# Per-bank handshake between TensorE and VectorE for the auxiliary PSUM jobs (projection, value, row max, row constant), with doubled semaphore counts and a four-part row maximum

A Trainium2 kernel in raw Bass, reviewed for correctness before it was run.

## The reference

~~~python
import numpy as np
import jax
import jax.numpy as jnp
def _softmax(x, axis=-1):
    return jax.nn.softmax(x, axis=axis)
def _gelu(x):
    return jax.nn.gelu(x, approximate=True)
def _silu(x):
    return jax.nn.silu(x)
def _sigmoid(x):
    return jax.nn.sigmoid(x)
def _layernorm(x, axis=-1, eps=1e-05):
    m = jnp.mean(x, axis=axis, keepdims=True)
    v = jnp.var(x, axis=axis, keepdims=True)
    return (x - m) / jnp.sqrt(v + eps)
def _scatter_add(tgt, idx, src, axis=0):
    return tgt.at[idx].add(src)
def _segment_sum(src, seg, n):
    return jax.ops.segment_sum(src, seg, n)
kernel_name = 'mk_adj_preln_d2_adj_r2_4a18cd'
def setup_inputs(seed: int=0):
    np.random.seed(seed)
    _w = jnp.asarray
    def _rec_inputs():
        import jax
        import jax.numpy as jnp
        _gk = jax.random.key(seed)
        x = -0.0005207 + 1.001 * jax.random.normal(jax.random.fold_in(_gk, 1), (2048, 256), jnp.float32)
        _w = (1.0 + jnp.arange(2048, dtype=jnp.float32)) ** (-0.5)
        _w = _w / _w.mean()
        _pij = jnp.clip(0.0078125 * _w[:, None] * _w[None, :], 0.0, 1.0)
        _a = jax.random.uniform(jax.random.fold_in(_gk, 2), (2048, 2048)) < _pij
        _af = _a.astype(jnp.float32)
        adj = _af
        return (x, adj)
    x, adj = _rec_inputs()
    def _L0_gnn_setup():
        import jax, jax.numpy as jnp
        import numpy as np
        N = 2048
        INPUT_DIM = 256
        KEY_DIM = 64
        OUT_DIM = 256
        N_HEADS = 8
        IDENTITY_BIAS = 0.01
        MASK_VAL = 1e+16
        def _xavier(key, shape, gain=np.sqrt(2.0)):
            std = gain * np.sqrt(2.0 / (shape[-2] + shape[-1]))
            return jax.random.normal(key, shape, dtype=jnp.float32) * np.float32(std)
        key = jax.random.key(seed)
        kx, ka, kk, kq, kv, ko = jax.random.split(key, 6)
        node_matrix = jax.random.normal(kx, (N, INPUT_DIM), dtype=jnp.float32)
        adjacency_matrix = jax.random.bernoulli(ka, 0.01, (N, N)).astype(jnp.float32)
        Wks = _xavier(kk, (N_HEADS, INPUT_DIM, KEY_DIM))
        Wqs = _xavier(kq, (N_HEADS, INPUT_DIM, KEY_DIM))
        Wvs = _xavier(kv, (N_HEADS, INPUT_DIM, KEY_DIM))
        Wo = _xavier(ko, (N_HEADS, KEY_DIM, OUT_DIM))
        return {'node_matrix': node_matrix, 'adjacency_matrix': adjacency_matrix, 'Wks': Wks, 'Wqs': Wqs, 'Wvs': Wvs, 'Wo': Wo}
    _L0_gnn_all = _L0_gnn_setup()
    _L0_gnn_in = {k: v for k, v in _L0_gnn_all.items() if k in ('Wks', 'Wqs', 'Wvs', 'Wo')}
    del _L0_gnn_all
    def _L1_gnn_setup():
        import jax, jax.numpy as jnp
        import numpy as np
        EPS = 1e-08
        key = jax.random.key(seed)
        k1, k2, k3, k4 = jax.random.split(key, 4)
        N, IN, OUT = (4096, 256, 256)
        x = jax.random.normal(k1, (N, IN), dtype=jnp.float32)
        adj = jax.random.uniform(k2, (N, N), dtype=jnp.float32)
        W = jax.random.normal(k3, (OUT, IN), dtype=jnp.float32) * (1.0 / np.sqrt(IN))
        b = jax.random.normal(k4, (OUT,), dtype=jnp.float32) * 0.01
        return {'x': x, 'adj': adj, 'W': W, 'b': b}
    _L1_gnn_all = _L1_gnn_setup()
    _L1_gnn_in = {k: v for k, v in _L1_gnn_all.items() if k in ('W', 'b')}
    del _L1_gnn_all
    return {'x': x, 'adj': adj, 'L0_gnn_Wks': _L0_gnn_in['Wks'], 'L0_gnn_Wqs': _L0_gnn_in['Wqs'], 'L0_gnn_Wvs': _L0_gnn_in['Wvs'], 'L0_gnn_Wo': _L0_gnn_in['Wo'], 'L1_gnn_W': _L1_gnn_in['W'], 'L1_gnn_b': _L1_gnn_in['b']}
def reference(x, adj, L0_gnn_Wks, L0_gnn_Wqs, L0_gnn_Wvs, L0_gnn_Wo, L1_gnn_W, L1_gnn_b):
    import jax
    import jax.numpy as jnp
    def _L0_gnn_ref(node_matrix, adjacency_matrix, Wks, Wqs, Wvs, Wo):
        import jax, jax.numpy as jnp
        import numpy as np
        N = 2048
        INPUT_DIM = 256
        KEY_DIM = 64
        OUT_DIM = 256
        N_HEADS = 8
        IDENTITY_BIAS = 0.01
        MASK_VAL = 1e+16
        def _xavier(key, shape, gain=np.sqrt(2.0)):
            std = gain * np.sqrt(2.0 / (shape[-2] + shape[-1]))
            return jax.random.normal(key, shape, dtype=jnp.float32) * np.float32(std)
        n = node_matrix.shape[0]
        kd = Wks.shape[-1]
        eye = jnp.eye(n, dtype=node_matrix.dtype)
        adj = jnp.maximum(adjacency_matrix, eye)
        q = jnp.einsum('nd,hdk->hnk', node_matrix, Wqs)
        k = jnp.einsum('nd,hdk->hnk', node_matrix, Wks)
        v = jnp.einsum('nd,hdk->hnk', node_matrix, Wvs)
        scores = jnp.einsum('hqk,hmk->hqm', q, k) * kd ** (-0.5)
        scores = scores + IDENTITY_BIAS * eye - MASK_VAL * (1.0 - adj)
        att = jax.nn.softmax(scores, axis=-1)
        return jnp.einsum('hqm,hmk,hko->qo', att, v, Wo)
    def _L1_gnn_ref(x, adj, W, b):
        import jax, jax.numpy as jnp
        import numpy as np
        EPS = 1e-08
        deg = adj.sum(axis=1)
        dis = (deg + EPS) ** (-0.5)
        a_norm = dis[:, None] * adj * dis[None, :]
        h = a_norm @ x
        return h @ W.T + b
    h = jnp.maximum(_layernorm(x, axis=-1), 0.0)
    x = x + _L0_gnn_ref(h, adj, L0_gnn_Wks, L0_gnn_Wqs, L0_gnn_Wvs, L0_gnn_Wo)
    h = jnp.maximum(_layernorm(x, axis=-1), 0.0)
    x = x + _L1_gnn_ref(h, adj, L1_gnn_W, L1_gnn_b)
    return x
_drawn_inputs = setup_inputs
def setup_inputs(seed=0):
    import zlib
    import numpy as np
    out = dict(_drawn_inputs(seed))
    spreads = {}
    factors = {'L1_gnn_b': 8.0}
    for name, (base, spread) in spreads.items():
        noise = np.random.default_rng([zlib.crc32(name.encode()), seed]).standard_normal(out[name].shape)
        drawn = base * np.exp(spread * noise) if base else spread * noise
        out[name] = jnp.asarray(drawn.astype(out[name].dtype))
    for name, factor in factors.items():
        out[name] = (out[name] * factor).astype(out[name].dtype)
    return out
~~~

## The kernel before

This version passed the check below.

Parts that the change does not touch are left out, as marked.

~~~python
import concourse.bass as bass
from concourse import mybir
from contextlib import ExitStack
LAG = 3
LAG_BUFS = 4
LEAD = 3
PIECES = (1.3, 1.3, 0.65, 0.65)
AHEAD = (1.3, 7.8, 14.3, 20.8)
SPACING = 0.99
def place_jobs(jobs, steps):
    places, at = [], 0.0
    for _ in range(steps):
        for piece in PIECES:
            at += piece
            places.append(at)
    rest = (at - AHEAD[-1] - 3.0) / (len(jobs) - len(AHEAD)) * SPACING
    out, p = [[] for _ in places], 0
    for n, job in enumerate(jobs):
        want = AHEAD[n] if n < len(AHEAD) else AHEAD[-1] + 3.0 + (n - len(AHEAD)) * rest
        while places[p] < want - 1e-6:
            p += 1
        out[p].append(job)
# ... lines 23 to 34 left out
def adj_preln_kernel(nc, x, adj, Wks, Wqs, Wvs, Wo, W1, b1, out):
# ... lines 36 to 38 left out
    ALU = mybir.AluOpType
    ACT = mybir.ActivationFunctionType
    N, D = x.shape
    H, _, KD = Wqs.shape
    P = 128
    NT = N // P
    KT = D // P
    HK = H * KD
    CT = HK // P
    QB = 512
    NB = N // QB
    TB = QB // P
    MP = NT // 2
    ST = NB * MP
    HALF = 1024
    LN_EPS, DEG_EPS = 1e-5, 1e-8
    BIG = float(2 ** 53)
    MASK_STEP, DIAG_EPS = mask_constants()
    WS = 64.0
    VW = 2 * KD + 1
    JOBS = aux_jobs(NB, TB, N // HALF)
    NJ = len(JOBS) + 1
    POS = {job: i for i, job in enumerate(JOBS)}
    CROW_LAST = ("crow", NB // 2 - 1)
    PERIOD = JOBS[:LEAD] + [CROW_LAST] + JOBS[LEAD:]
    def job(h, kind, i):
        if (kind, i) == CROW_LAST:
            return (h + 1) * NJ + (LEAD - 1 if not (isinstance(h, int) and h == H - 1) else -1)
# ... lines 67 to 91 left out
    mask_dram = nc.dram_tensor("mask_rows", (NT, P, N), bf16, kind="Internal").ap()
    ctx = ExitStack()
    with ctx:
        def sb(name, shape, dt):
            return ctx.enter_context(nc.sbuf_tensor(name, shape, dt))
        def pb(name, shape, dt):
            return ctx.enter_context(nc.psum_tensor(name, shape, dt))
        def sem(name):
            return ctx.enter_context(nc.semaphore(name))
        mask_T = sb("mask_T", [P, NT, N], bf16)
        mask_row = sb("mask_row", [P, 2, N], bf16)
        packs = sb("packs", [P, 2, 4, N], fp16)
        split_hi = sb("split_hi", [P, HALF], fp16)
        split_lo = sb("split_lo", [P, HALF], fp16)
        values = sb("values", [P, 2, NT, VW], fp16)
        hT = sb("hT", [P, 2, KT, N], fp16)
        wqk = sb("wqk", [P, 2, KT, H, 2 * KD], fp16)
        wv = sb("wv", [P, 2, KT, HK], fp16)
        work = sb("work", [P, 6 * 1024], fp32)
        heads_out = sb("heads_out", [P, NT, HK], fp32)
        junk = sb("junk", [P, HALF], bf16)
        id32 = sb("id32", [P, P], fp32)
        id16 = sb("id16", [P, P], fp16)
        idb = sb("idb", [P, P], bf16)
        mask_id = sb("mask_id", [P, P], fp16)
        diag_floor = sb("diag_floor", [P, P], bf16)
        cmax = sb("cmax", [P, 2, NT, 2], fp32)
        c16 = sb("c16", [P, 2, NT], fp16)
        o_lo = sb("o_lo", [P, TB, KD], fp32)
        o_sum = sb("o_sum", [P, TB, KD], fp32)
        o_rec = sb("o_rec", [P, TB], fp32)
        stats = sb("stats", [P, NT, 6], fp32)
        mv = sb("mv", [P, NT, 2], fp32)
        ve = sb("ve", [P, NT], fp32)
        root = sb("root", [P, NT], fp32)
        rstd = sb("rstd", [P, NT], fp32)
# ... lines 128 to 132 left out
        adj_diag = sb("adj_diag", [P, NT], fp32)
        def kA(p): return packs[:, p, 0, :]
        def kB(p): return packs[:, p, 1, :]
        def qA(p): return packs[:, p, 2, :]
        def qB(p): return packs[:, p, 3, :]
        def prob(s): return work[:, 1024 * (s % 2):1024 * (s % 2) + 1024]
        def prob_hi(s): return work[:, 2048 + 512 * (s % LAG_BUFS):2560 + 512 * (s % LAG_BUFS)].bitcast(fp16)
# ... lines 140 to 143 left out
        NA = 3
# ... lines 145 to 147 left out
        NM = 6
        mask_packs = packs[:, 1, :, :].bitcast(bf16)
        def mask_buf(t):
            return mask_packs[:, t % NM, :] if t % NM < 4 else mask_row[:, t % NM - 4, :]
        def masks_stored(eng):
            for i in range(NM):
                eng.wait_ge(mask_stored[i], 16 * len(range(i, NT, NM)))
        late = wqk[:, :, :, :, :].rearrange("p a t h c -> p (a t h c)").bitcast(fp32)
        wo = late[:, 0:CT * D].rearrange("p (c d) -> p c d", d=D)
# ... lines 157 to 231 left out
        NC = 5
        @block.sync
        def _(sp):
            for i in range(4):
                part = slice(i * NT // 4, (i + 1) * NT // 4)
                sp.dma_start(x_in[:, part, :], x_rows[:, part, :]).then_inc(x_parts[i], 16)
            for t in range(KT):
                for src, c in ((Wqs, 0), (Wks, KD)):
                    sp.dma_start(wqk_in[:, t, :, c:c + KD],
                                 src[:, t * P:(t + 1) * P, :].rearrange("h p k -> p h k")).then_inc(w_loaded, 16)
                sp.dma_start(wv_in[:, t, :].rearrange("p (h k) -> p h k", h=H),
                             Wvs[:, t * P:(t + 1) * P, :].rearrange("h p k -> p h k")).then_inc(w_loaded, 16)
            def store_mask(t):
                sp.wait_ge(mask_built, t + 1)
                sp.dma_start(mask_dram[t], mask_buf(t)[:, :]).then_inc(mask_stored[t % NM], 16)
            for t in range(NT):
                if t >= NA:
                    sp.wait_ge(mask_raw, t - NA + 1)
                sp.dma_start(rows_in[:, t % NA, :], adj_rows[t]).then_inc(rows_loaded[t % NA], 16)
                if t >= NA:
                    store_mask(t - NA)
            for t in range(NT - NA, NT):
                store_mask(t)
            masks_stored(sp)
            sp.wait_ge(maskT_filled, NT)
            sp.wait_ge(aux_done, job(0, "max", 2 * NT - 1) + 1)
            def mask_rows(h):
                for t in range(NT):
                    if t >= 2:
                        sp.wait_ge(aux_done, job(h, "max", 2 * t - 3) + 1)
                    elif not (isinstance(h, int) and h == 1):
                        sp.wait_ge(aux_done, job(h - 1, "max", 2 * (NT + t) - 3) + 1)
                    sp.dma_start(mask_row[:, t % 2, :], mask_dram[t]).then_inc(mask_loaded[t % 2], 16)
            mask_rows(1)
            with sp.Fori(0, (H - 2) // 2) as i:
                mask_rows(2 * i + 2)
                mask_rows(2 * i + 3)
            sp.wait_ge(scores_ready, (H - 1) * ST)
            sp.dma_start(x2, x_rows).then_inc(x_again, 16)
            sp.wait_ge(aux_done, job(H - 1, "max", 0) + 1)
            sp.dma_start(wo, Wo.rearrange("h k d -> (h k) d").rearrange("(c p) d -> p c d", p=P))\
                .then_inc(late_loaded, 16)
            sp.dma_start(w1_in, W1.rearrange("(t p) d -> p t d", p=P)).then_inc(late_loaded, 16)
            sp.dma_start(bias, b1.rearrange("(a d) -> a d", a=1).to_broadcast([P, D])).then_inc(late_loaded, 16)
            for t in range(NT):
                sp.wait_ge(y_ready, t + 1)
                sp.dma_start(out_rows[:, t, :], x2[:, t, :]).then_inc(out_stored, 16)
            sp.wait_ge(out_stored, 16 * NT)
        @block.gpsimd
        def _(pool):
            g = nc.gpsimd
            g.memset(id32[:, :], 0.0).then_inc(order_pool, 1)
            g.memset(diag_floor[:, :], -BIG).then_inc(order_pool, 1)
            pool.wait_ge(order_pool, 2)
            g.affine_select(out=id32[:, :], in_=id32[:, :], compare_op=ALU.not_equal, fill=1.0,
                            base=0, pattern=[[-1, P]], channel_multiplier=1).then_inc(consts, 1)
            g.affine_select(out=diag_floor[:, :], in_=diag_floor[:, :], compare_op=ALU.not_equal,
                            fill=DIAG_EPS, base=0, pattern=[[-1, P]], channel_multiplier=1).then_inc(consts, 1)
            pool.wait_ge(consts, 2)
            g.tensor_copy(id16[:, :], id32[:, :]).then_inc(consts, 1)
            g.tensor_copy(idb[:, :], id32[:, :]).then_inc(consts, 1)
            g.tensor_scalar(mask_id[:, :], id32[:, :], MASK_STEP, None, ALU.mult).then_inc(consts, 1)
            def low_parts(h):
                for s in range(ST):
                    if pool_step(s):
                        pool.wait_ge(hi_done, h * ST + s + 1)
                        g.tensor_tensor(prob_lo(s), prob(s), prob_hi(s), ALU.subtract).then_inc(lo_pool, 1)
            masks_stored(pool)
            pool.wait_ge(maskT_filled, NT)
            pool.wait_ge(aux_done, job(0, "max", 2 * NT - 1) + 1)
            g.memset(packs[64:65, 1, 1, :], -1.0).then_inc(order_pool, 1)
            pool.wait_ge(order_pool, 3)
            low_parts(0)
            with pool.Fori(0, (H - 2) // 2) as i:
                low_parts(2 * i + 1)
                low_parts(2 * i + 2)
            low_parts(H - 1)
            pool.wait_ge(late_loaded, 48)
            for b in range(NB):
                pool.wait_ge(g_norm, b + 1)
                rows = x2[:, b * TB:(b + 1) * TB, :]
                g.tensor_tensor(rows, rows, bias.rearrange("p (o d) -> p o d", o=1).to_broadcast([P, TB, D]),
                                ALU.add).then_inc(x2b_ready, 1)
        @block.scalar
        def _(act):
            a = nc.scalar
            for half in range(2):
                cols = slice(half * NT // 2, (half + 1) * NT // 2)
                act.wait_ge(var_ready, half + 1)
                a.activation(root[:, cols], ve[:, cols], ACT.Sqrt).then_inc(root_ready, 1)
            def raw_mask(t):
                act.wait_ge(rows_loaded[t % NA], 16 * (t // NA + 1))
                if t >= NM:
                    act.wait_ge(mask_stored[t % NM], 16 * (t // NM))
                    act.wait_ge(maskT_filled, t - NM + 1)
                    act.wait_ge(aux_done, job(0, "max", 2 * (t - NM) + 1) + 1)
                a.activation(mask_buf(t)[:, :], rows_in[:, t % NA, :], ACT.Copy, scale=BIG, bias=-BIG,
                             accum_out=deg[:, t:t + 1]).then_inc(mask_raw, 1)
            def keep_mask_T(t):
                act.wait_ge(maskT_filled, t + 1)
                a.activation(mask_T[:, 0:MP, t * P:(t + 1) * P],
                             sc_bf(t)[:, 0:HALF].rearrange("p (m q) -> p m q", q=P), ACT.Copy).then_inc(maskT_act, 1)
            for t in range(NT):
                if t % 8 == 0:
                    act.wait_ge(rstd_ready, t // 8 + 1)
                last = a.activation(h_in[:, t, :], x_in[:, t, :], ACT.Relu,
                                    bias=shift[:, t:t + 1], scale=rstd[:, t:t + 1])
                if t % 8 == 7:
                    last.then_inc(norm_done, 1)
            for g in range(2 * KT):
                half, t = g // KT, g % KT
                act.wait_ge(tr_done, g + 1)
                a.activation(hT[:, 0, t, half * HALF:(half + 1) * HALF], group_ps(g), ACT.Copy).then_inc(tr_hi, 1)
                if g == KT - 1:
                    raw_mask(0)
# ... lines 347 to 351 left out
            def probabilities(h, first):
                for s in range(ST):
                    n = h * ST + s
                    act.wait_ge(scores_ready, n + 1)
                    if not first or s >= 2:
                        ps = s - 2 if s >= 2 else s - 2 + ST
                        dve_n, pool_n = lo_count(h if s >= 2 else h - 1, ps)
                        if pool_step(ps):
                            act.wait_ge(lo_pool, pool_n)
                        else:
                            act.wait_ge(lo_dve, dve_n)
                    a.activation(prob(s), sc_flat(s), ACT.Exp).then_inc(exp_done, 1)
                    if not first or s >= LAG_BUFS:
                        act.wait_ge(pv_done, n - LAG_BUFS + 1)
                    act.wait_ge(exp_done, n + 1)
                    a.activation(prob_hi(s), prob(s), ACT.Copy).then_inc(hi_done, 1)
            probabilities(0, True)
# ... lines 369 to 371 left out
            probabilities(H - 1, False)
            act.wait_ge(var_ready, 3)
            a.activation(deg_root[:, :], dis[:, :], ACT.Sqrt).then_inc(root_ready, 1)
            act.wait_ge(pv_done, H * ST)
            act.wait_ge(w1_tr, 1)
            a.activation(w1T.rearrange("p a b -> p (a b)"), scores_ps[0][:, 1, :], ACT.Copy).then_inc(w1_used, 1)
            for t in range(NT):
                act.wait_ge(ot_filled, t + 1)
                if t >= 2:
                    act.wait_ge(wo_done, t - 1)
                a.activation(ot_sb(t), scores_ps[t % 2][:, 0, :], ACT.Copy).then_inc(ot_ready, 1)
                if t % TB == TB - 1:
                    b = t // TB
                    act.wait_ge(var_ready, 4 + b)
                    a.activation(root[:, b * TB:t + 1], ve[:, b * TB:t + 1], ACT.Sqrt).then_inc(root_ready, 1)
                if t % TB == 2 and t > TB or t == NT - 1:
                    for b in ([t // TB - 1] if t < NT - 1 else [NB - 1]):
                        act.wait_ge(rstd_ready, 3 + b)
                        if b >= 2:
                            act.wait_ge(g_ready, b - 1)
                        for u in range(TB):
                            k = b * TB + u
                            last = a.activation(g_f(b)[:, u * D:(u + 1) * D], x2[:, k, :], ACT.Relu,
                                                bias=shift[:, k:k + 1], scale=rstd[:, k:k + 1])
                        last.then_inc(g_norm, 1)
                        act.wait_ge(g_norm, b + 1)
                        a.activation(g_split[:, b * TB:(b + 1) * TB, 0, :],
                                     g_f(b).rearrange("p (t d) -> p t d", d=D), ACT.Copy).then_inc(g_hi, 1)
            for b in range(NB):
                act.wait_ge(agg_done, b + 1)
                if b < 2:
                    act.wait_ge(g_ready, NB)
                else:
                    act.wait_ge(y_done, TB * (b - 1))
                a.activation(agg_sb(b), sc_flat(b), ACT.Copy).then_inc(agg_ready, 1)
        @block.vector
        def _(dve):
            v = nc.vector
            chain = {"base": 0, "n": 0}
            def link(ins):
                chain["n"] += 1
                return ins.then_inc(order_dve, 1)
            def settle():
                dve.wait_ge(order_dve, chain["base"] + chain["n"])
            def newton_rsqrt(y, r, value, w):
# ... lines 417 to 429 left out
            for half in range(2):
                cols = slice(half * NT // 2, (half + 1) * NT // 2)
                for t in range(half * NT // 2, (half + 1) * NT // 2):
                    if t % (NT // 4) == 0:
                        dve.wait_ge(x_parts[t // (NT // 4)], 16)
                    link(v.bn_stats(stats[:, t, :], x_in[:, t, :]))
                settle()
                for t in range(half * NT // 2, (half + 1) * NT // 2):
                    link(v.bn_aggr(mv[:, t, :], stats[:, t, :]))
                settle()
                v.tensor_scalar(ve[:, cols], mv[:, cols, 1], LN_EPS, None, ALU.add).then_inc(var_ready, 1)
                dve.wait_ge(root_ready, half + 1)
                newton_rsqrt(rstd[:, cols], root[:, cols], ve[:, cols], newton[:, cols])
                v.scalar_tensor_tensor(out=shift[:, cols], in0=mv[:, cols, 0], scalar=-1.0, in1=rstd[:, cols],
                                       op0=ALU.mult, op1=ALU.mult).then_inc(rstd_ready, 1)
            dve.wait_ge(w_loaded, 16 * 3 * KT)
            for src, dst, q in ((wqk_in[:, :, :, 0:KD], wqk[:, :, :, :, 0:KD], True),
                                (wqk_in[:, :, :, KD:2 * KD], wqk[:, :, :, :, KD:2 * KD], False),
                                (wv_in, wv[:, :, :, :], False)):
                scale = WS * KD ** -0.5 if q else WS
                for t in range(KT):
                    link(v.tensor_scalar(dst[:, 0, t], src[:, t], scale, None, ALU.mult))
                    settle()
                    link(v.scalar_tensor_tensor(out=dst[:, 1, t], in0=src[:, t], scalar=scale, in1=dst[:, 0, t],
                                                op0=ALU.mult, op1=ALU.subtract))
            settle()
            dve.sem_inc(w_split, 1)
            for g in range(2 * KT):
                half, t = g // KT, g % KT
                cols = slice(half * HALF, (half + 1) * HALF)
                dve.wait_ge(tr_hi, g + 1)
                v.tensor_tensor(hT[:, 1, t, cols], group_ps(g), hT[:, 0, t, cols], ALU.subtract).then_inc(tr_used, 1)
            def drain(h, kind, i, par, in_loop, masks_here=False):
                n = job(h, kind, i)
                if kind == "proj":
                    dve.wait_ge(aux_ready, n + 1)
                    link(v.tensor_scalar(split_hi[:, :], aux_flat, 1.0 / WS, None, ALU.mult))
                    settle()
                    ins = v.scalar_tensor_tensor(out=split_lo[:, :], in0=aux_flat, scalar=1.0 / WS,
                                                 in1=split_hi[:, :], op0=ALU.mult, op1=ALU.subtract)
                    ins.then_inc(aux_done, 1)
                    cols = slice(i * HALF, (i + 1) * HALF)
                    dve.wait_ge(aux_done, n + 1)
                    if in_loop and i == 0 and not (isinstance(h, int) and h == 1):
                        dve.wait_ge(scores_ready, (h - 1) * ST)
                    v.tensor_copy(kA(par)[0:64, cols], split_hi[64:128, :])
                    v.tensor_copy(kA(par)[64:128, cols], split_hi[64:128, :])
                    v.tensor_copy(qA(par)[0:64, cols], split_hi[0:64, :])
                    v.tensor_copy(qA(par)[64:128, cols], split_lo[0:64, :])
                    v.tensor_copy(qB(par)[0:64, cols], split_hi[0:64, :])
                    v.tensor_copy(kB(par)[0:64, cols], split_lo[64:128, :]).then_inc(packs_ready, 1)
                    dve.wait_ge(packs_ready, 2 * h + i + 1)
                elif kind == "value":
                    vals = values[:, par, :, :]
                    src = aux_flat.rearrange("p (m k) -> p m k", k=KD)
                    if in_loop and not (isinstance(h, int) and h == 1):
                        dve.wait_ge(pv_done, (h - 1) * ST)
                    dve.wait_ge(aux_ready, n + 1)
                    link(v.tensor_scalar(vals[:, :, KD:2 * KD], src, 1.0 / WS, None, ALU.mult))
                    settle()
                    v.scalar_tensor_tensor(out=vals[:, :, 0:KD], in0=src, scalar=1.0 / WS,
                                           in1=vals[:, :, KD:2 * KD], op0=ALU.mult, op1=ALU.subtract)\
                        .then_inc(aux_done, 1)
                elif kind == "max":
                    t, half = i // 2, i % 2
                    if not masks_here and half == 0:
                        dve.wait_ge(mask_loaded[t % 2], 16 * ((h - 1) * (NT // 2) + t // 2 + 1))
                    dve.wait_ge(aux_ready, n + 1)
                    if in_loop:
                        dve.sem_inc(max_begun, 1)
                    rows = mask_buf(t)[:, :] if masks_here else mask_row[:, t % 2, :]
                    v.tensor_tensor_reduce(out=junk[:, :], in0=aux_flat,
                                           in1=rows[:, half * HALF:(half + 1) * HALF],
                                           scale=1.0, scalar=-3e38, op0=ALU.add, op1=ALU.max,
                                           accum_out=cmax[:, par, t, half:half + 1]).then_inc(aux_done, 1)
                    if i % (4 * TB) == 4 * TB - 1:
                        tiles = slice(i // (4 * TB) * 2 * TB, (i // (4 * TB) + 1) * 2 * TB)
                        dve.wait_ge(aux_done, n + 1)
                        v.tensor_tensor(c16[:, par, tiles], cmax[:, par, tiles, 0], cmax[:, par, tiles, 1],
                                        ALU.max).then_inc(c_ready, 1)
                else:
                    dve.wait_ge(aux_ready, n + 1)
                    v.tensor_copy(qB(par)[64:65, i * HALF:(i + 1) * HALF], aux_flat[0:1, :]).then_inc(aux_done, 1)
            dve.wait_ge(consts, NC)
            def finish_mask(t):
                blk = mask_buf(t)[:, t * P:(t + 1) * P]
                dve.wait_ge(mask_raw, t + 1)
                if t >= 1:
                    dve.wait_ge(mask_built, t)
                link(v.tensor_tensor_reduce(out=o_sum[:, 0:P // KD, :].rearrange("p t k -> p (t k)"), in0=blk,
                                            in1=id32[:, :], scale=1.0, scalar=0.0, op0=ALU.mult, op1=ALU.add,
                                            accum_out=adj_diag[:, t:t + 1]))
                settle()
                v.tensor_tensor(blk, blk, diag_floor[:, :], ALU.max).then_inc(mask_built, 1)
            def keep_mask_T(t):
                dve.wait_ge(maskT_filled, t + 1)
                v.tensor_copy(mask_T[:, MP:NT, t * P:(t + 1) * P],
                              sc_bf(t)[:, HALF:2 * HALF].rearrange("p (m q) -> p m q", q=P)).then_inc(maskT_dve, 1)
            finish_mask(0)
            for t, (kind, i) in enumerate(JOBS[0:3]):
# ... lines 530 to 533 left out
            for t in range(3, NT + 1):
# ... lines 535 to 537 left out
                for kind, i in before:
                    drain(0, kind, i, 0, False, masks_here=True)
                keep_mask_T(t - 1)
                for kind, i in after:
                    drain(0, kind, i, 0, False, masks_here=True)
            masks_stored(dve)
            def evacuate(h, b):
                settle()
                link(v.reciprocal(o_rec[:, :], acc[:, :, 2 * KD]))
                link(v.tensor_copy(o_lo[:, :, :], acc[:, :, 0:KD]))
                settle()
                v.tensor_tensor(o_sum[:, :, :], acc[:, :, KD:2 * KD], o_lo[:, :, :], ALU.add).then_inc(acc_used, 1)
                dve.wait_ge(acc_used, NB * h + b + 1)
                link(v.tensor_tensor(heads_out[:, b * TB:(b + 1) * TB, bass.ds(h * KD, KD)], o_sum[:, :, :],
                                     o_rec[:, :].rearrange("p (t o) -> p t o", o=1).to_broadcast([P, TB, KD]),
                                     ALU.mult))
            LINKS = 3 * NB + 3
            links0 = chain["n"]
            def period(h, par, first, last):
                if not first:
                    chain["base"], chain["n"] = LINKS * h + (links0 - 3), 0
                def low(hh, st):
                    if not pool_step(st):
                        dve.wait_ge(hi_done, hh * ST + st + 1)
                        v.tensor_tensor(prob_lo(st), prob(st), prob_hi(st), ALU.subtract).then_inc(lo_dve, 1)
                def drains(slot):
                    for kind, i in at_slot[slot]:
                        if (kind, i) == CROW_LAST:
                            drain(h, kind, i, par, True)
                        elif not last:
                            drain(h + 1, kind, i, 1 - par, True)
                for s in range(ST):
                    drains(4 * s)
# ... lines 571 to 577 left out
                    if s == LAG - 1 and not first:
                        dve.wait_ge(pv_done, h * ST)
                        evacuate(h - 1, NB - 1)
                    drains(4 * s + 3)
                low(h, ST - 1)
                if not last:
                    want = LINKS - (3 if first else 0)
                    assert chain["n"] - (links0 if first else 0) == want, (chain["n"], want)
            period(0, 0, True, False)
            with dve.Fori(0, (H - 2) // 2) as i:
                period(2 * i + 1, 1, False, False)
# ... lines 589 to 603 left out
            for t in range(NT):
                blk = mask_T[:, t, t * P:(t + 1) * P]
                v.scalar_tensor_tensor(out=blk, in0=idb[:, :], scalar=adj_diag[:, t:t + 1], in1=blk,
                                       op0=ALU.mult, op1=ALU.add).then_inc(adjT_ready, 1)
            dve.wait_ge(root_ready, 3)
            link(v.tensor_copy(ve[:, :], dis[:, :]))
# ... lines 610 to 612 left out
            for t in range(NT):
# ... lines 614 to 620 left out
                if t % TB == TB - 1:
# ... lines 622 to 635 left out
                    dve.sem_inc(rstd_ready, 1)
                if t % TB == TB - 1 and t >= 2 * TB - 1 or t == NT - 1:
                    for b in ([t // TB - 1] + ([NB - 1] if t == NT - 1 else [])):
                        dve.wait_ge(g_hi, b + 1)
                        v.tensor_tensor(g_split[:, b * TB:(b + 1) * TB, 1, :],
                                        g_f(b).rearrange("p (t d) -> p t d", d=D),
                                        g_split[:, b * TB:(b + 1) * TB, 0, :], ALU.subtract).then_inc(g_ready, 1)
            link(v.tensor_scalar(dis[:, :], dis[:, :], 4.0, None, ALU.mult))
            settle()
            dve.wait_ge(x2b_ready, NB)
            for t in range(NT):
                dve.wait_ge(y_done, t + 1)
                v.scalar_tensor_tensor(out=x2[:, t, :], in0=acc_ps[:, t % 2, 0:D], scalar=dis[:, t:t + 1],
                                       in1=x2[:, t, :], op0=ALU.mult, op1=ALU.add).then_inc(y_ready, 1)
        @block.tensor
        def _(pe):
            m = nc.tensor
            pe.wait_ge(consts, NC)
            for g in range(2 * KT):
                half, t = g // KT, g % KT
                if t == 0:
                    pe.wait_ge(norm_done, half + 1)
                for u in range(8):
                    last = m.transpose(group_ps(g)[:, u * P:(u + 1) * P], h_in[:, half * 8 + u, t * P:(t + 1) * P],
                                       id32[:, :])
                last.then_inc(tr_done, 1)
            pe.wait_ge(w_split, 1)
            pe.wait_ge(tr_used, 2 * KT)
            TERMS = ((0, 0), (1, 0), (0, 1))
            def fill(h, kind, i, par, in_loop):
                n = job(h, kind, i)
                if kind == "max" and i == 0:
                    pe.wait_ge(packs_ready, 2 * h + 2)
                if kind == "crow":
                    pe.wait_ge(c_ready, NB // 2 * h + i + 1)
                if in_loop or n >= 1:
                    pe.wait_ge(aux_done, n)
                if kind == "proj":
                    if in_loop:
                        pe.sem_inc(proj_begun, 1)
                    for c in range(2):
                        cols = slice(i * HALF + c * QB, i * HALF + (c + 1) * QB)
                        steps = [(t, wp, hp) for t in range(KT) for wp, hp in TERMS]
                        for k, (t, wp, hp) in enumerate(steps):
                            weights = wqk[:, wp, t, :, :].rearrange("p h c -> p (h c)")
                            last = m.matmul(aux_ps[:, c, :], weights[:, bass.ds(h * 2 * KD, 2 * KD)],
                                            hT[:, hp, t, cols], start=(k == 0), stop=(k == len(steps) - 1))
                elif kind == "value":
                    for u in range(NT):
                        steps = [(t, wp, hp) for t in range(KT) for wp, hp in TERMS]
                        for k, (t, wp, hp) in enumerate(steps):
                            last = m.matmul(aux_flat[:, u * KD:(u + 1) * KD], hT[:, hp, t, u * P:(u + 1) * P],
                                            wv[:, wp, t, bass.ds(h * KD, KD)],
                                            start=(k == 0), stop=(k == len(steps) - 1))
                elif kind == "max":
                    t, half = i // 2, i % 2
                    for c in range(2):
                        k0 = half * HALF + c * QB
                        last = m.matmul(aux_ps[:, c, :], qA(par)[:, t * P:(t + 1) * P], kA(par)[:, k0:k0 + QB],
                                        start=True, stop=True)
                else:
                    for u in range(2 * TB):
                        t = i * 2 * TB + u
                        last = m.matmul(aux_flat[0:1, u * P:(u + 1) * P], c16[:, par, t:t + 1],
                                        id16[:, :], start=True, stop=True)
                last.then_inc(aux_ready, 1)
            def transpose_mask(t):
                pe.wait_ge(mask_built, t + 1)
                if t >= 2:
                    pe.wait_ge(maskT_act, t - 1)
                    pe.wait_ge(maskT_dve, t - 1)
                for u in range(NT):
                    last = m.transpose(sc_bf(t)[:, u * P:(u + 1) * P], mask_buf(t)[:, u * P:(u + 1) * P],
                                       idb[:, :])
                last.then_inc(maskT_filled, 1)
# ... lines 711 to 717 left out
                if t < NT:
                    transpose_mask(t)
                for kind, i in after:
                    fill(0, kind, i, 0, False)
            pe.wait_ge(maskT_act, NT)
            pe.wait_ge(maskT_dve, NT)
            def scores(h, s, par, first, a):
                b, pair = s // MP, s % MP
                if s % (2 * MP) == 0 and a == 0:
                    pe.wait_ge(aux_done, job(h, "crow", b // 2) + 1)
                if a == 0 and (not first or s >= 2):
                    pe.wait_ge(exp_done, h * ST + s - 1)
                q = slice(b * QB, (b + 1) * QB)
                t = 2 * pair + a
                k = slice(t * P, (t + 1) * P)
                dst = scores_ps[s % 2][:, a, :]
                m.matmul(dst, kA(par)[:, k], qA(par)[:, q], start=True, stop=False)
                m.matmul(dst, kB(par)[0:65, k], qB(par)[0:65, q], start=False, stop=False)
                last = m.matmul(dst, mask_id[:, :], mask_T[:, t, q], start=False, stop=True)
                if a == 1:
                    last.then_inc(scores_ready, 1)
            def weigh(h, s, par, first, a):
                b, pair = s // MP, s % MP
                dve_n, pool_n = lo_count(h, s)
# ... lines 742 to 745 left out
                if pair == 0 and a == 0 and not (first and b == 0):
                    pe.wait_ge(acc_used, NB * h + b)
                t = 2 * pair + a
                for u in range(TB):
                    cols = slice(a * QB + u * P, a * QB + (u + 1) * P)
                    m.matmul(acc[:, u, 0:VW], prob_hi(s)[:, cols], values[:, par, t, :],
                             start=(t == 0 and u % 2 == 0), stop=False, skip_group_check=True)
                    last = m.matmul(acc[:, u, KD:VW], prob_lo(s)[:, cols], values[:, par, t, KD:VW],
                                    start=False, stop=(t == NT - 1), skip_group_check=True)
                if a == 1:
                    last.then_inc(pv_done, 1)
            def period(h, par, first, last):
                def fills(slot):
                    for kind, i in at_slot[slot]:
# ... lines 760 to 807 left out
            pe.wait_ge(adjT_ready, NT)
            pe.wait_ge(g_ready, NB)
            def aggregate(b):
                if b >= 2:
# ... lines 812 to 849 left out
_INS = ['x', 'adj', 'L0_gnn_Wks', 'L0_gnn_Wqs', 'L0_gnn_Wvs', 'L0_gnn_Wo', 'L1_gnn_W', 'L1_gnn_b']
_OUTS = [((2048, 256), 'float32')]
def kernel(**inputs):
# ... lines 853 to 858 left out
    for name in _INS:
        a = _np.ascontiguousarray(inputs[name])
        arrays[f"in_{name}_dram"] = a
        args.append(nc.dram_tensor(f"in_{name}_dram", a.shape, _mybir.dt.from_np(a.dtype), kind="ExternalInput").ap())
    for i, (shape, dtype) in enumerate(_OUTS):
        dt = _mybir.dt.from_np(_np.dtype(dtype))
        args.append(nc.dram_tensor(f"out_{i}_dram", shape, dt, kind="ExternalOutput").ap())
# ... lines 866 to 870 left out
~~~

## The change

The auxiliary PSUM tile spans two banks, and the old version handed it over whole, so TensorE could not refill it until VectorE had drained both. The change makes `aux_ready` and `aux_done` count banks, two per job. Projection and max jobs then pass each 512-column bank on its own, and TensorE can refill bank 0 while VectorE still reads bank 1. Value and crow jobs keep the whole-tile handover and add 2 at once. The row maximum becomes four partial maxima in `cmax`, combined by one `tensor_reduce`.

~~~diff
--- before.py
+++ after.py
@@ -114,9 +114,9 @@
         id16 = sb("id16", [P, P], fp16)
         idb = sb("idb", [P, P], bf16)
         mask_id = sb("mask_id", [P, P], fp16)
         diag_floor = sb("diag_floor", [P, P], bf16)
-        cmax = sb("cmax", [P, 2, NT, 2], fp32)
+        cmax = sb("cmax", [P, 2, NT, N // QB], fp32)
         c16 = sb("c16", [P, 2, NT], fp16)
         o_lo = sb("o_lo", [P, TB, KD], fp32)
         o_sum = sb("o_sum", [P, TB, KD], fp32)
         o_rec = sb("o_rec", [P, TB], fp32)
@@ -253,23 +253,23 @@
             for t in range(NT - NA, NT):
                 store_mask(t)
             masks_stored(sp)
             sp.wait_ge(maskT_filled, NT)
-            sp.wait_ge(aux_done, job(0, "max", 2 * NT - 1) + 1)
+            sp.wait_ge(aux_done, 2 * job(0, "max", 2 * NT - 1) + 2)
             def mask_rows(h):
                 for t in range(NT):
                     if t >= 2:
-                        sp.wait_ge(aux_done, job(h, "max", 2 * t - 3) + 1)
+                        sp.wait_ge(aux_done, 2 * job(h, "max", 2 * t - 3) + 2)
                     elif not (isinstance(h, int) and h == 1):
-                        sp.wait_ge(aux_done, job(h - 1, "max", 2 * (NT + t) - 3) + 1)
+                        sp.wait_ge(aux_done, 2 * job(h - 1, "max", 2 * (NT + t) - 3) + 2)
                     sp.dma_start(mask_row[:, t % 2, :], mask_dram[t]).then_inc(mask_loaded[t % 2], 16)
             mask_rows(1)
             with sp.Fori(0, (H - 2) // 2) as i:
                 mask_rows(2 * i + 2)
                 mask_rows(2 * i + 3)
             sp.wait_ge(scores_ready, (H - 1) * ST)
             sp.dma_start(x2, x_rows).then_inc(x_again, 16)
-            sp.wait_ge(aux_done, job(H - 1, "max", 0) + 1)
+            sp.wait_ge(aux_done, 2 * job(H - 1, "max", 0) + 2)
             sp.dma_start(wo, Wo.rearrange("h k d -> (h k) d").rearrange("(c p) d -> p c d", p=P))\
                 .then_inc(late_loaded, 16)
             sp.dma_start(w1_in, W1.rearrange("(t p) d -> p t d", p=P)).then_inc(late_loaded, 16)
             sp.dma_start(bias, b1.rearrange("(a d) -> a d", a=1).to_broadcast([P, D])).then_inc(late_loaded, 16)
@@ -297,9 +297,9 @@
                         pool.wait_ge(hi_done, h * ST + s + 1)
                         g.tensor_tensor(prob_lo(s), prob(s), prob_hi(s), ALU.subtract).then_inc(lo_pool, 1)
             masks_stored(pool)
             pool.wait_ge(maskT_filled, NT)
-            pool.wait_ge(aux_done, job(0, "max", 2 * NT - 1) + 1)
+            pool.wait_ge(aux_done, 2 * job(0, "max", 2 * NT - 1) + 2)
             g.memset(packs[64:65, 1, 1, :], -1.0).then_inc(order_pool, 1)
             pool.wait_ge(order_pool, 3)
             low_parts(0)
             with pool.Fori(0, (H - 2) // 2) as i:
@@ -323,9 +323,9 @@
                 act.wait_ge(rows_loaded[t % NA], 16 * (t // NA + 1))
                 if t >= NM:
                     act.wait_ge(mask_stored[t % NM], 16 * (t // NM))
                     act.wait_ge(maskT_filled, t - NM + 1)
-                    act.wait_ge(aux_done, job(0, "max", 2 * (t - NM) + 1) + 1)
+                    act.wait_ge(aux_done, 2 * job(0, "max", 2 * (t - NM) + 1) + 2)
                 a.activation(mask_buf(t)[:, :], rows_in[:, t % NA, :], ACT.Copy, scale=BIG, bias=-BIG,
                              accum_out=deg[:, t:t + 1]).then_inc(mask_raw, 1)
             def keep_mask_T(t):
                 act.wait_ge(maskT_filled, t + 1)
@@ -461,16 +461,18 @@
                 v.tensor_tensor(hT[:, 1, t, cols], group_ps(g), hT[:, 0, t, cols], ALU.subtract).then_inc(tr_used, 1)
             def drain(h, kind, i, par, in_loop, masks_here=False):
                 n = job(h, kind, i)
                 if kind == "proj":
-                    dve.wait_ge(aux_ready, n + 1)
-                    link(v.tensor_scalar(split_hi[:, :], aux_flat, 1.0 / WS, None, ALU.mult))
-                    settle()
-                    ins = v.scalar_tensor_tensor(out=split_lo[:, :], in0=aux_flat, scalar=1.0 / WS,
-                                                 in1=split_hi[:, :], op0=ALU.mult, op1=ALU.subtract)
-                    ins.then_inc(aux_done, 1)
+                    for c in range(2):
+                        part = slice(c * QB, (c + 1) * QB)
+                        dve.wait_ge(aux_ready, 2 * n + 1 + c)
+                        link(v.tensor_scalar(split_hi[:, part], aux_ps[:, c, :], 1.0 / WS, None, ALU.mult))
+                        settle()
+                        v.scalar_tensor_tensor(out=split_lo[:, part], in0=aux_ps[:, c, :], scalar=1.0 / WS,
+                                               in1=split_hi[:, part], op0=ALU.mult, op1=ALU.subtract)\
+                            .then_inc(aux_done, 1)
                     cols = slice(i * HALF, (i + 1) * HALF)
-                    dve.wait_ge(aux_done, n + 1)
+                    dve.wait_ge(aux_done, 2 * n + 2)
                     if in_loop and i == 0 and not (isinstance(h, int) and h == 1):
                         dve.wait_ge(scores_ready, (h - 1) * ST)
                     v.tensor_copy(kA(par)[0:64, cols], split_hi[64:128, :])
                     v.tensor_copy(kA(par)[64:128, cols], split_hi[64:128, :])
@@ -483,34 +485,36 @@
                     vals = values[:, par, :, :]
                     src = aux_flat.rearrange("p (m k) -> p m k", k=KD)
                     if in_loop and not (isinstance(h, int) and h == 1):
                         dve.wait_ge(pv_done, (h - 1) * ST)
-                    dve.wait_ge(aux_ready, n + 1)
+                    dve.wait_ge(aux_ready, 2 * n + 2)
                     link(v.tensor_scalar(vals[:, :, KD:2 * KD], src, 1.0 / WS, None, ALU.mult))
                     settle()
                     v.scalar_tensor_tensor(out=vals[:, :, 0:KD], in0=src, scalar=1.0 / WS,
                                            in1=vals[:, :, KD:2 * KD], op0=ALU.mult, op1=ALU.subtract)\
-                        .then_inc(aux_done, 1)
+                        .then_inc(aux_done, 2)
                 elif kind == "max":
                     t, half = i // 2, i % 2
                     if not masks_here and half == 0:
                         dve.wait_ge(mask_loaded[t % 2], 16 * ((h - 1) * (NT // 2) + t // 2 + 1))
-                    dve.wait_ge(aux_ready, n + 1)
-                    if in_loop:
-                        dve.sem_inc(max_begun, 1)
                     rows = mask_buf(t)[:, :] if masks_here else mask_row[:, t % 2, :]
-                    v.tensor_tensor_reduce(out=junk[:, :], in0=aux_flat,
-                                           in1=rows[:, half * HALF:(half + 1) * HALF],
-                                           scale=1.0, scalar=-3e38, op0=ALU.add, op1=ALU.max,
-                                           accum_out=cmax[:, par, t, half:half + 1]).then_inc(aux_done, 1)
+                    for c in range(2):
+                        quarter = 2 * half + c
+                        dve.wait_ge(aux_ready, 2 * n + 1 + c)
+                        if in_loop:
+                            dve.sem_inc(max_begun, 1)
+                        v.tensor_tensor_reduce(out=junk[:, c * QB:(c + 1) * QB], in0=aux_ps[:, c, :],
+                                               in1=rows[:, quarter * QB:(quarter + 1) * QB],
+                                               scale=1.0, scalar=-3e38, op0=ALU.add, op1=ALU.max,
+                                               accum_out=cmax[:, par, t, quarter:quarter + 1]).then_inc(aux_done, 1)
                     if i % (4 * TB) == 4 * TB - 1:
                         tiles = slice(i // (4 * TB) * 2 * TB, (i // (4 * TB) + 1) * 2 * TB)
-                        dve.wait_ge(aux_done, n + 1)
-                        v.tensor_tensor(c16[:, par, tiles], cmax[:, par, tiles, 0], cmax[:, par, tiles, 1],
-                                        ALU.max).then_inc(c_ready, 1)
+                        dve.wait_ge(aux_done, 2 * n + 2)
+                        v.tensor_reduce(out=c16[:, par, tiles], in_=cmax[:, par, tiles, :],
+                                        axis=mybir.AxisListType.X, op=ALU.max).then_inc(c_ready, 1)
                 else:
-                    dve.wait_ge(aux_ready, n + 1)
-                    v.tensor_copy(qB(par)[64:65, i * HALF:(i + 1) * HALF], aux_flat[0:1, :]).then_inc(aux_done, 1)
+                    dve.wait_ge(aux_ready, 2 * n + 2)
+                    v.tensor_copy(qB(par)[64:65, i * HALF:(i + 1) * HALF], aux_flat[0:1, :]).then_inc(aux_done, 2)
             dve.wait_ge(consts, NC)
             def finish_mask(t):
                 blk = mask_buf(t)[:, t * P:(t + 1) * P]
                 dve.wait_ge(mask_raw, t + 1)
@@ -550,9 +554,9 @@
                 dve.wait_ge(acc_used, NB * h + b + 1)
                 link(v.tensor_tensor(heads_out[:, b * TB:(b + 1) * TB, bass.ds(h * KD, KD)], o_sum[:, :, :],
                                      o_rec[:, :].rearrange("p (t o) -> p t o", o=1).to_broadcast([P, TB, KD]),
                                      ALU.mult))
-            LINKS = 3 * NB + 3
+            LINKS = 3 * NB + 5
             links0 = chain["n"]
             def period(h, par, first, last):
                 if not first:
                     chain["base"], chain["n"] = LINKS * h + (links0 - 3), 0
@@ -667,39 +671,46 @@
                 if kind == "max" and i == 0:
                     pe.wait_ge(packs_ready, 2 * h + 2)
                 if kind == "crow":
                     pe.wait_ge(c_ready, NB // 2 * h + i + 1)
-                if in_loop or n >= 1:
-                    pe.wait_ge(aux_done, n)
+                def bank(c):
+                    if in_loop or n >= 1:
+                        pe.wait_ge(aux_done, 2 * n - 1 + c)
                 if kind == "proj":
-                    if in_loop:
-                        pe.sem_inc(proj_begun, 1)
                     for c in range(2):
+                        bank(c)
+                        if in_loop:
+                            pe.sem_inc(proj_begun, 1)
                         cols = slice(i * HALF + c * QB, i * HALF + (c + 1) * QB)
                         steps = [(t, wp, hp) for t in range(KT) for wp, hp in TERMS]
                         for k, (t, wp, hp) in enumerate(steps):
                             weights = wqk[:, wp, t, :, :].rearrange("p h c -> p (h c)")
                             last = m.matmul(aux_ps[:, c, :], weights[:, bass.ds(h * 2 * KD, 2 * KD)],
                                             hT[:, hp, t, cols], start=(k == 0), stop=(k == len(steps) - 1))
+                        last.then_inc(aux_ready, 1)
                 elif kind == "value":
+                    bank(1)
                     for u in range(NT):
                         steps = [(t, wp, hp) for t in range(KT) for wp, hp in TERMS]
                         for k, (t, wp, hp) in enumerate(steps):
                             last = m.matmul(aux_flat[:, u * KD:(u + 1) * KD], hT[:, hp, t, u * P:(u + 1) * P],
                                             wv[:, wp, t, bass.ds(h * KD, KD)],
                                             start=(k == 0), stop=(k == len(steps) - 1))
+                    last.then_inc(aux_ready, 2)
                 elif kind == "max":
                     t, half = i // 2, i % 2
                     for c in range(2):
                         k0 = half * HALF + c * QB
-                        last = m.matmul(aux_ps[:, c, :], qA(par)[:, t * P:(t + 1) * P], kA(par)[:, k0:k0 + QB],
-                                        start=True, stop=True)
+                        bank(c)
+                        m.matmul(aux_ps[:, c, :], qA(par)[:, t * P:(t + 1) * P], kA(par)[:, k0:k0 + QB],
+                                 start=True, stop=True).then_inc(aux_ready, 1)
                 else:
+                    bank(1)
                     for u in range(2 * TB):
                         t = i * 2 * TB + u
                         last = m.matmul(aux_flat[0:1, u * P:(u + 1) * P], c16[:, par, t:t + 1],
                                         id16[:, :], start=True, stop=True)
-                last.then_inc(aux_ready, 1)
+                    last.then_inc(aux_ready, 2)
             def transpose_mask(t):
                 pe.wait_ge(mask_built, t + 1)
                 if t >= 2:
                     pe.wait_ge(maskT_act, t - 1)
@@ -723,9 +734,9 @@
             pe.wait_ge(maskT_dve, NT)
             def scores(h, s, par, first, a):
                 b, pair = s // MP, s % MP
                 if s % (2 * MP) == 0 and a == 0:
-                    pe.wait_ge(aux_done, job(h, "crow", b // 2) + 1)
+                    pe.wait_ge(aux_done, 2 * job(h, "crow", b // 2) + 2)
                 if a == 0 and (not first or s >= 2):
                     pe.wait_ge(exp_done, h * ST + s - 1)
                 q = slice(b * QB, (b + 1) * QB)
                 t = 2 * pair + a
~~~

## The check

The check is the build for the chip, then a run in the instruction-level simulator with its race detector on. The run must end, and the outputs must be finite and agree with the reference within bounds. The ways it can end:

A. it passes
B. a data race: two accesses to the same memory (SBUF, PSUM or DRAM) that nothing orders, a PSUM bank conflict among them
C. a semaphore race: a wait that different increments can meet, or an increment or clear that is not ordered with a wait and can change what the wait sees
D. deadlock or hang: instructions wait on each other for ever, whether the build finds the cycle, the simulator stops, or the run times out
E. NaN or inf turns up in an output or on the way
F. wrong values: finite, but they differ from the reference by more than the check allows
G. a read of memory that was never written or still holds another tile's data, or an access out of bounds
H. the build refuses the kernel: no space, an operand or instruction that the hardware rules do not allow, or a check of the builder such as low-precision accumulation
I. the chip stops the program with an error

## The review, before the run

**Bank handshake.** After jobs 0..n-1, `aux_done` stands at 2n. `bank(c)` waits for `2 * n - 1 + c`.
- Bank 0 needs the previous job's first drain (2n-1), and bank 1 needs its second (2n).
- If the previous job was value or crow, the count jumps from 2n-2 to 2n, so the odd threshold is met only once both banks are free.
- Value and crow call `bank(1)`, which demands the full 2n before either bank is written.
- On the VectorE side, `2 * n + 1 + c` and `2 * n + 2` match one or two increments of `aux_ready`.
- In the projection drain, `settle()` puts the `tensor_scalar` before the subtraction that increments `aux_done`, so both reads of a bank precede its release.

`aux_ps[:, c, :]` is 512 fp32, exactly one 2 KiB bank. Overlapped write and read therefore fall in different banks, which the PSUM page of the Trainium skill allows.

**Remote waits.** Every visible old `job + 1` became `2 * job + 2`: SP `mask_rows` and the late weights, Pool's memset of row 64, ACT `raw_mask`, and PE `scores`. Each still means the whole job is drained, so mask reloads cannot overtake the second quarter's read.

**Job numbering.** With 36 entries in `JOBS` plus the late crow, NJ is 37. The last crow of head 7 is job 295 and waits for 590, which is 2 × 295 earlier increments.

**Same-engine hazards.**
- `junk` is split by `c`. The next write to half 0 follows TTR → `aux_done` 2n+1 → `bank(0)` → matmul → `aux_ready` 2n+3.
- The two halves of one job are disjoint, as are their `cmax` quarters.
- `split_hi` and `split_lo` parts are disjoint. The pack copies wait for `2 * n + 2`, and the next projection follows the `packs_ready` wait.
- Two `aux_done` increments can now be in flight on VectorE. The passing version already relied on in-order increments from one engine, as in `tr_done` and `y_ready`.

**Link count.** Two projections give 4 links, value 1, and four evacuations 12, for a total of 17 = `3 * NB + 5`. The first period lacks one evacuation and has 14 = LINKS - 3. The base `LINKS * h + (links0 - 3)` still holds, and the assert passes.

**`proj_begun` and `max_begun`.** Both now count twice per job. No visible wait reads them. Each increment follows a wait directly, and the new code keeps that order for each bank. They fire at dispatch, ahead of the matmul or reduction that follows, so they could not protect that instruction's data anyway.

**Deadlock.** The wait for bank 1 equals the old wait and the wait for bank 0 is weaker. Nothing waits for a later point in program order than before.

**Indices and values.** `quarter * QB` equals `half * HALF + c * QB`, matching `k0`. All four `cmax` quarters are written before a reduce over eight tiles. The maximum of four fp32 values rounded once to fp16 is the same value as before.

**Space.** `cmax` grows from 256 to 512 bytes per partition. The visible tensors, plus about five `[P, NT]` ones in the omitted lines, come to about 212,180 bytes. The SBUF page of the Trainium skill gives about 208 KiB usable, 212,992 bytes. It fits, with under 1 KiB spare.

**Least trusted.** Two forms new to this file could be refused at build.
- `.then_inc(aux_done, 2)` and `.then_inc(aux_ready, 2)` sit on compute instructions. The overview page of the Trainium skill lists compute semaphores as incrementing by 1, and every visible compute increment before was 1. The argument is general, and a larger step has an ordinary meaning for a `wait_ge`.
- `v.tensor_reduce(out=c16...)` writes fp16. A low-precision check could object, but a maximum accumulates no rounding error.

Neither is enough to outweigh a handshake that closes everywhere it can be traced.

Chances: A 0.71, B 0.04, C 0.03, D 0.03, E 0.01, F 0.03, G 0.01, H 0.13, I 0.01.

Forecast: A

## The result

The version passed the check.

## Which parts matter

Each of these was run through the same check:

- the change without its part at lines 327 to 487 (from `act.wait_ge(aux_done, job(0, "max", 2 * (t - NM) + 1) + 1)`) of the kernel before: was refused by the build ("AssertionError: (88, 14) /   line 875, in kernel: adj_preln_kernel(nc, *args) /   line 407, in adj_preln_kernel: @block.vector")
- the change without its part at lines 492 to 554 (from `.then_inc(aux_done, 1)`) of the kernel before: was refused by the build ("AssertionError: (92, 12) /   line 875, in kernel: adj_preln_kernel(nc, *args) /   line 407, in adj_preln_kernel: @block.vector")
- the change without its part at lines 694 to 727 (from `last = m.matmul(aux_ps[:, c, :], qA(par)[:, t * P:(t + 1) * P], kA(par`) of the kernel before: was refused by the build ("AssertionError: I-4574: 2 semaphore updates (aux_ready, aux_ready) on one instruction; bass accepts 1. The compiler would reject aux_ready. Put aux_ready on a later instruction. /   line 875, in kernel: adj_preln_kernel(nc, *args) /   line 654, in adj_preln_kernel: @block.tensor")

## Why

The full change was built and simulated with the race detector on, and it passed. The riskiest place is the handover of the two PSUM banks, which rests on counts.

**Bank release.** After n jobs `aux_done` stands at 2n, and TensorE waits for `2 * n - 1 + c`. Take n = 5, with job 4 a projection or max job. Bank 0 needs 9, the first increment of job 4's drain, and bank 1 needs 10, the second. In a projection drain, `settle()` completes the `tensor_scalar` before the `scalar_tensor_tensor` that carries the increment, so both reads of that bank are over. Value and crow jobs write through `aux_flat`, call `bank(1)` and so wait for all 2n. With `bank(0)` there, they could write bank 1 while VectorE reads it (not run).

**Bank filled.** Each bank's last matmul raises `aux_ready` by 1 in projection and max jobs. Value and crow jobs add 2 on their last matmul. VectorE waits for `2 * n + 1 + c` or `2 * n + 2`, which fits because every job adds exactly two.

**Waits on other engines.** In `raw_mask`, ACT waits for `2 * job(0, "max", 2 * (t - NM) + 1) + 2`. If that had stayed at `+ 1` without the doubling, the threshold would be half the new count. That wait would then no longer show by itself that the mask row had been read (not run).

**Reuse on VectorE.** Part c of `junk` is written again only after a chain: the old reduction raises `aux_done`, `bank(c)` passes, the matmul runs, and `aux_ready` rises. `cmax` holds four quarters per tile, and the `tensor_reduce` waits for `2 * n + 2`, so the last quarter is in. Rounding the maximum to fp16 gives the same value either way.

**Link count.** `settle()` depends on `LINKS`. A period has 4 projection links, 1 value link and 12 evacuation links, so 17. The first period lacks one evacuation and has 14. The full build passed the assert on both counts, and two of the partial versions fit them:
- With the old projection drain and the new `LINKS`, the build stops with `(88, 14)`. The old first period has 2 + 1 + 9 = 12 links, so `links0` was 76.
- With the new projection drain and the old `LINKS`, it stops with `(92, 12)`. Here 92 - 14 gives `links0` 78, which is two more because head 0's two projections each gained a link.

The drain and the constant must therefore change together.

**One increment per instruction.** The third partial version kept the old tail of `fill`, whose `last.then_inc(aux_ready, 1)` comes after all branches. A job whose new branch had already put `aux_ready` on `last` then had two updates on one instruction, and the builder refused it: "bass accepts 1".

**What is not settled.** All three partial versions stopped in the build, so none of them ran an instruction. They show nothing about the bank thresholds or the doubled waits. Those rest on the counts above and on the one passing run. The role of `proj_begun` and `max_begun`, which now rise twice per job, is not shown either, since no printed line waits on them.

## On a chip

TensorE can now write one bank while VectorE reads the other. The PSUM page cited in the review reports that accesses to different banks run clean on trn2, but no run of this kernel on a chip is shown. The increments of 2 on compute instructions passed the builder and the simulator, while the overview page cited there names 1 as the compute step, so their behaviour on a chip is not shown.

## The review in hindsight

The forecast was right. The deciding step was the count "Bank 0 needs the previous job's first drain (2n-1), and bank 1 needs its second (2n)", together with the note that value and crow demand both banks.

The link count was also worked with numbers, "a total of 17" and "has 14 = LINKS - 3". The full build later passed the assert on both figures, and the two partial builds that mixed the old and new projection drain and `LINKS` failed it.

The largest doubt, 0.13 on a build refusal, was put on the increments of 2 and the fp16 `tensor_reduce`. The pass shows that the builder accepts both.

The builder's limit that a partial version did hit, one semaphore update per instruction, was not checked in the review. The new code meets it by moving the shared trailing increment into each branch of `fill`.

## What to carry to other kernels

When a handover is split from whole tiles to banks, recompute every threshold on the semaphore, including waits on other engines, and make jobs that keep the whole-tile handover add the full count and wait for both banks. Count again any bookkeeping constant that depends on the number of instructions, since two partial versions here were refused for exactly that. When a shared trailing increment moves into branches, check that no instruction keeps two updates. A partial version that fails in the build says nothing about the ordering at run time.
